# A change to a kernel

A Trainium2 kernel in raw Bass. Each change is traced through the code before it is run; then its result is given, and at the end why.

## The inputs

From the reference program:

~~~python
kernel_name = 'mk_macaron_d1_jaxref_r4_1bcb00'
_drawn_inputs = setup_inputs
def setup_inputs(seed: int=0):
    np.random.seed(seed)
    _w = jnp.asarray
    def _L0_attn_setup():
        import jax, jax.numpy as jnp
        import numpy as np
        HEADS, D_MODEL, D_V = (16, 256, 64)
        D_K = D_MODEL // HEADS
        key = jax.random.key(seed)
        k1, k2, k3, k4, k5 = jax.random.split(key, 5)
        B, T = (2, 512)
        s = 1.0 / np.sqrt(D_MODEL)
        return {'x': jax.random.normal(k1, (B, T, D_MODEL), dtype=jnp.float32), 'Wq': jax.random.normal(k2, (D_MODEL, HEADS * D_K), dtype=jnp.float32) * s, 'Wk': jax.random.normal(k3, (D_MODEL, HEADS * D_K), dtype=jnp.float32) * s, 'Wv': jax.random.normal(k4, (D_MODEL, HEADS * D_V), dtype=jnp.float32) * s, 'Wo': jax.random.normal(k5, (HEADS * D_V, D_MODEL), dtype=jnp.float32) * (1.0 / np.sqrt(HEADS * D_V))}
    _L0_attn_in = _L0_attn_setup()
    def _L0_ffn_setup():
        import jax, jax.numpy as jnp
        import numpy as np
        E = 8
        K = 2
        C = 256
        F = 512
        EPS = 1e-05
        key = jax.random.key(seed)
        ks = jax.random.split(key, 6)
        x = jax.random.normal(ks[0], (2, 256, C), dtype=jnp.float32)
        ln_gamma = 1.0 + 0.02 * jax.random.normal(ks[1], (C,), dtype=jnp.float32)
        ln_beta = 0.02 * jax.random.normal(ks[2], (C,), dtype=jnp.float32)
        gate_w = jax.random.normal(ks[3], (E, C), dtype=jnp.float32) / np.sqrt(C)
        w1 = jax.random.normal(ks[4], (E, F, C), dtype=jnp.float32) / np.sqrt(C)
        w2 = jax.random.normal(ks[5], (E, C, F), dtype=jnp.float32) / np.sqrt(F)
        return {'x': x, 'ln_gamma': ln_gamma, 'ln_beta': ln_beta, 'gate_w': gate_w, 'w1': w1, 'w2': w2}
    _L0_ffn_in = _L0_ffn_setup()
    _d = {'L0_attn_x': _L0_attn_in['x'], 'L0_attn_Wq': _L0_attn_in['Wq'], 'L0_attn_Wk': _L0_attn_in['Wk'], 'L0_attn_Wv': _L0_attn_in['Wv'], 'L0_attn_Wo': _L0_attn_in['Wo'], 'L0_ffn_ln_gamma': _L0_ffn_in['ln_gamma'], 'L0_ffn_ln_beta': _L0_ffn_in['ln_beta'], 'L0_ffn_gate_w': _L0_ffn_in['gate_w'], 'L0_ffn_w1': _L0_ffn_in['w1'], 'L0_ffn_w2': _L0_ffn_in['w2']}
    _x0 = _d['L0_attn_x']
    _d['L0_attn_x'] = jax.random.normal(jax.random.fold_in(jax.random.key(seed), 1), (8, 512, 256), dtype=_x0.dtype)
    del _x0
    return _d
def setup_inputs(seed=0):
    import zlib
    import numpy as np
    out = dict(_drawn_inputs(seed))
    spreads = {}
    factors = {'L0_ffn_ln_gamma': 10.276, 'L0_ffn_ln_beta': 9.339}
    for name, (base, spread) in spreads.items():
        noise = np.random.default_rng([zlib.crc32(name.encode()), seed]).standard_normal(out[name].shape)
        drawn = base * np.exp(spread * noise) if base else spread * noise
        out[name] = jnp.asarray(drawn.astype(out[name].dtype))
    for name, factor in factors.items():
        out[name] = (out[name] * factor).astype(out[name].dtype)
    return out
~~~

## The kernel

This version passes the check below. Parts that the changes do not touch are left out, as marked.

~~~python
from contextlib import ExitStack
import concourse.bass as bass
from concourse import mybir
ALU = mybir.AluOpType
ACT = mybir.ActivationFunctionType
AX = mybir.AxisListType
F32 = mybir.dt.float32
F32R = mybir.dt.float32r
BF16 = mybir.dt.bfloat16
I32 = mybir.dt.int32
P = 128
B, T, C = 8, 512, 256
N = B * T
NT = N // P
TB = T // P
KC = C // P
E, TOPK, F = 8, 2, 512
KF = F // P
NS = N * TOPK // P + E
EPS = 1e-5
WE = KC * F
assert WE == KF * C
HEADS, DK, DV = 16, 16, 64
NEG = -3.0e38
STAGED = 3
class Steps:
    def __init__(self, eng, sem):
        self.eng, self.sem, self.base, self.k = eng, sem, 0, 0
    def did(self, ins):
        ins.then_inc(self.sem, 1)
        self.k += 1
    def settle(self):
        self.eng.wait_ge(self.sem, self.base + self.k)
    def loop(self, start, end, per, body):
        first = self.base + self.k
        with self.eng.Fori(start, end) as i:
            self.base, self.k = i * per + (first - start * per), 0
            body(i)
            assert self.k == per, (self.k, per)
        self.base, self.k = first + (end - start) * per, 0
# ... lines 41 to 46 left out
class Core:
    QUARTERS = 4
    def __init__(self, nc, ctx, ins):
        self.nc, self.ins = nc, ins
        def sb(name, shape, dt):
            return ctx.enter_context(nc.sbuf_tensor(name, shape, dt))
        def sem(name):
            return ctx.enter_context(nc.semaphore(name))
        self.sem = sem
        psum = ctx.enter_context(nc.psum_tensor("psum", [P, 8, 512], F32))
        self.bank = [psum[:, i, :] for i in range(8)]
# ... lines 58 to 60 left out
        self.before = sb("before", [P, P], BF16)
        self.ones = sb("ones", [P, P], BF16)
        self.zeros = sb("zeros", [P, P], BF16)
        self.slot_iota = sb("slot_iota", [P, P], BF16)
        self.e_iota = sb("e_iota", [P, E], F32)
        self.token = sb("token", [P, NT], F32)
        self.fresh = sb("fresh", [P, E, NT], F32)
        self.gw = sb("gw", [P, KC, E], F32)
        self.gamma = sb("gamma", [P, KC], F32)
        self.beta = sb("beta", [P, KC], F32)
        self.beta_rep = sb("beta_rep", [P, KC, P], F32)
        self.minus_half = sb("minus_half", [P, NT], F32)
        self.pos = sb("pos", [P, NT * TOPK], I32)
        self.weight = sb("weight", [P, TOPK, NT], F32)
        self.y_pair = sb("y_pair", [P, 2, TOPK, C], F32)
        self.y_ids = sb("y_ids", [P, 2 * TOPK], I32)
        self.x_rows = [sem(f"x_loaded{q}") for q in range(self.QUARTERS)]
# ... lines 78 to 83 stand in the diff
        sp.dma_start(self.gamma[:], self.ins["gamma"]).then_inc(self.small, 16)
        sp.dma_start(self.beta[:], self.ins["beta"]).then_inc(self.small, 16)
# ... lines 86 to 89 left out
    def pool(self, pool):
        c = Steps(pool, self.const)
        c.did(pool.memset(self.minus_half[:], -0.5))
        c.did(pool.memset(self.ident[:], 0.0))
# ... lines 94 to 104 left out
        c.did(pool.affine_select(out=self.ident[:], in_=self.ident[:], compare_op=ALU.not_equal, fill=1.0,
                                 base=0, pattern=[[-1, P]], channel_multiplier=1))
        c.did(pool.affine_select(out=self.before[:], in_=self.before[:], compare_op=ALU.is_gt, fill=0.0,
                                 base=0, pattern=[[1, P]], channel_multiplier=-1))
        c.settle()
        assert c.k == self.CONSTS
    def vector(self, dve):
        dve.wait_ge(self.const, self.CONSTS)
        dve.wait_ge(self.small, 48)
        dve.memset(self.fresh[:, :, 0:1], 0.0).then_inc(self.beta_ready, 1)
        for k in range(KC):
            dve.tensor_scalar(self.beta_rep[:, k, :], self.ident[:], 0.0, self.beta[:, k:k + 1],
                              ALU.mult, ALU.add).then_inc(self.beta_ready, 1)
        dve.wait_ge(self.beta_ready, 1 + KC)
class MoeMemory:
    def __init__(self, nc, ctx):
        def sb(name, shape, dt):
            return ctx.enter_context(nc.sbuf_tensor(name, shape, dt))
        with nc.sbuf_tensor("y_gathered", [P, 2, 4, TOPK, C], F32) as yg:
# ... lines 124 to 127 left out
        self.woff = sb("woff", [P, NS], I32)
        self.ids = sb("ids", [P, NS], I32)
        self.idc = [sb(f"idc{i}", [P, 4 * TOPK], I32) for i in range(2)]
        te = [P, NT, E]
        with ExitStack() as ctx:
            self.stats = sb("stats", [P, NT // Core.QUARTERS, 6], F32)
            self.mv = sb("mv", [P, 2, NT], F32)
            self.var = sb("var_eps", [P, NT], F32)
            self.rstd = sb("rstd", [P, NT], F32)
            self.rr = sb("rr", [P, NT], F32)
            self.var2 = sb("var2_eps", [P, NT], F32)
            self.rstd2 = sb("rstd2", [P, NT], F32)
            self.xf = [sb(f"xf{i}", [P, 4, C], F32) for i in range(2)]
            self.xgt = [sb(f"xgt{i}", [P, KC, P], F32) for i in range(4)]
# ... lines 142 to 145 left out
            self.row = sb("row", [P, NT], F32)
# ... lines 147 to 158 left out
            self.slot = sb("slot", [P, NT * TOPK], F32)
            self.lane = sb("lane", [P, NT * TOPK], F32)
            self.past = sb("past", [P, NS, E], BF16)
            self.wsel = sb("wsel", [P, NS], F32)
            self.hot = [sb(f"hot{i}", [P, TOPK, P], F32R) for i in range(2)]
            self.vals = [sb(f"vals{i}", [P, TOPK, NS], F32R) for i in range(2)]
# ... lines 165 to 169 left out
            self.ht = [[sb(f"ht{i}_{x}", [P, F], F32R) for x in ("hi", "lo")] for i in range(2)]
            self.y = [sb(f"y{i}", [P, C], F32) for i in range(2)]
# ... lines 172 to 178 stand in the diff
        self.xf_d = nc.dram_tensor(f"{tag}_xf", [N, C], F32, kind="Internal")
        self.y_d = nc.dram_tensor(f"{tag}_y", [NS * P, C], F32, kind="Internal")
        def sem(name):
            return core.sem(f"{tag}_{name}")
        def two(name):
            return [sem(f"{name}{i}") for i in range(2)]
        self.staged_in = [sem(f"staged_in{i}") for i in range(STAGED)]
        self.hi_done = sem("hi_done")
        self.lo_done = sem("lo_done")
        self.dve_step = sem("dve_step")
        self.var_ready = sem("var_ready")
        self.rstd_ready = sem("rstd_ready")
        self.xf_ready = sem("xf_ready")
        self.xf_stored = two("xf_stored")
        self.xf_in_psum = sem("xf_in_psum")
# ... lines 194 to 200 left out
        self.hot_ready = sem("hot_ready")
        self.hot_used = two("hot_used")
# ... lines 203 to 210 stand in the diff
        self.xt_lo = sem("xt_lo")
        self.h_done = sem("h_done")
# ... lines 213 to 223 left out
    def sync(self, sp):
        rows = self.xf_d[:].rearrange("(t p) c -> p t c", p=P)
        with sp.Fori(0, NT // 8) as i:
            for p in range(2):
                sp.wait_ge(self.c.small, 48)
                sp.wait_ge(self.xf_ready, 8 * i + 4 * (p + 1))
                sp.dma_start(rows[:, bass.ds(8 * i + 4 * p, 4), :], self.m.xf[p][:]).then_inc(self.xf_stored[p], 16)
# ... lines 231 to 261 left out
    def pool(self, pool):
# ... lines 263 to 271 left out
        pool.wait_ge(self.var_ready, 1)
        pool.tensor_tensor(m.rstd[:], m.var[:], c.minus_half[:], ALU.pow).then_inc(self.rstd_ready, 1)
        pool.wait_ge(self.var_ready, 2)
        pool.tensor_tensor(m.rstd2[:], m.var2[:], c.minus_half[:], ALU.pow).then_inc(self.rstd_ready, 1)
        low_parts(range(self.EARLY, 2 * self.NCH))
# ... lines 277 to 279 left out
        with pool.Fori(0, NS // 2) as i:
            for p in range(2):
# ... lines 282 to 288 stand in the diff
    def wait_stored(self, eng):
        for p in range(2):
            eng.wait_ge(self.y_stored[p], 16 * (NS // 2))
    def gather_results(self, pool):
        m, c = self.m, self.c
        self.wait_stored(pool)
        with pool.Fori(0, NT // 8) as i:
            for p in range(2):
                g = 2 * i + p
                pool.wait_ge(self.yg_used[p], 4 * i)
# ... lines 299 to 305 stand in the diff
                                            in_offset=bass.IndirectOffsetOnAxis(ap=m.idc[p][:, q:q + 1], axis=0))\
                        .then_inc(self.y_back[p], 16)
    def vector(self, dve):
        m, c, bank = self.m, self.c, self.c.bank
        s = Steps(dve, self.dve_step)
        quarter = NT // c.QUARTERS
        for q in range(c.QUARTERS):
            dve.wait_ge(c.x_rows[q], 16)
            s.settle()
            for t in range(quarter):
                s.did(dve.bn_stats(m.stats[:, t, :], c.x[:, q * quarter + t, :]))
            s.settle()
            for t in range(quarter):
                s.did(dve.bn_aggr(m.mv[:, :, q * quarter + t], m.stats[:, t, :]))
        s.settle()
        dve.tensor_scalar(m.var[:], m.mv[:, 1, :], EPS, None, ALU.add).then_inc(self.var_ready, 1)
        dve.wait_ge(self.rstd_ready, 1)
        s.did(dve.tensor_tensor(m.rr[:], m.rstd[:], m.rstd[:], ALU.mult))
        s.settle()
        s.did(dve.tensor_tensor(m.rr[:], m.rr[:], m.mv[:, 1, :], ALU.mult))
        s.settle()
        dve.tensor_scalar(m.var2[:], m.rr[:], EPS, None, ALU.add).then_inc(self.var_ready, 1)
        with dve.Fori(0, NT // 8) as i:
            for p in range(2):
                dve.wait_ge(self.xf_stored[p], 16 * i)
                for q in range(4):
                    t = 8 * i + (4 * p + q)
                    dve.tensor_scalar(m.xf[p][:, q, :], c.x[:, bass.ds(t, 1), :].rearrange("p a c -> p (a c)"),
                                      m.mv[:, 0, bass.ds(t, 1)], m.rstd[:, bass.ds(t, 1)],
                                      ALU.subtract, ALU.mult).then_inc(self.xf_ready, 1)
                for q in range(4):
                    number = 8 * i + (4 * p + q)
                    dve.wait_ge(self.xf_in_psum, number + 1)
                    if p:
                        dve.wait_ge(self.scored, number - 3)
                    else:
                        dve.wait_ge(self.scored, 8 * i)
                    for k in range(KC):
                        dve.tensor_scalar(m.xgt[q][:, k, :], bank[q][:, k * P:(k + 1) * P], c.gamma[:, k:k + 1],
                                          None, ALU.mult).then_inc(self.xgt_ready, 1)
        self.route(dve, s)
        self.dve_tiles(dve)
    def route(self, dve, s):
        m, c, bank = self.m, self.c, self.c.bank
# ... lines 350 to 364 left out
        dve.sem_inc(self.shifted, 1)
# ... lines 366 to 396 left out
        for k in range(TOPK):
            do(dve.tensor_tensor(m.eq[:], m.oh[k][:], m.place[:].rearrange("p e t -> p t e"), ALU.mult))
            do(dve.tensor_reduce(m.posf[:, :, k], m.eq[:], AX.X, ALU.add))
# ... lines 400 to 402 left out
        do(dve.tensor_copy(m.slot[:], m.slot_i[:]))
        do(dve.scalar_tensor_tensor(out=m.lane[:], in0=m.slot[:], scalar=-float(P), in1=flat,
                                    op0=ALU.mult, op1=ALU.add))
        ne = [P, NS, E]
        do(dve.tensor_tensor(m.past[:], c.slot_iota[:, 0:NS].unsqueeze(2).to_broadcast(ne),
# ... lines 408 to 422 stand in the diff
        m, c = self.m, self.c
        with dve.Fori(0, NT // 8) as i:
            for p in range(2):
                dve.wait_ge(self.y_back[p], 16 * 4 * TOPK * i + 16 * 4 * TOPK)
                for k in range(TOPK):
                    if k:
                        dve.wait_ge(self.x_done, (4 * TOPK) * (2 * i + p) + 4)
                    for q in range(4):
                        t = 8 * i + (4 * p + q)
                        row = c.x[:, bass.ds(t, 1), :].rearrange("p a c -> p (a c)")
                        add = dve.scalar_tensor_tensor(out=row, in0=m.yg[p][:, q, k, :],
                                                       scalar=c.weight[:, k, bass.ds(t, 1)], in1=row,
                                                       op0=ALU.mult, op1=ALU.add)
                        add.then_inc(self.x_done, 1)
                dve.wait_ge(self.x_done, (4 * TOPK) * (2 * i + p) + 4 * TOPK)
                dve.sem_inc(self.yg_used[p], 4)
    def tensor(self, pe):
        m, c, bank, nc = self.m, self.c, self.c.bank, self.nc
        pe.wait_ge(c.const, c.CONSTS)
        pe.wait_ge(c.beta_ready, 1 + KC)
        for k in range(KC):
            nc.tensor.matmul(bank[6][:, 0:E], c.beta_rep[:, k, :], c.gw[:, k, :], start=k == 0, stop=k == KC - 1)
        def turn(i, p, q):
            pe.wait_ge(self.xf_ready, 8 * i + (4 * p + q + 1))
            for k in range(KC):
                last = nc.tensor.transpose(bank[q][:, k * P:(k + 1) * P], m.xf[p][:, q, k * P:(k + 1) * P], c.ident[:])
            last.then_inc(self.xf_in_psum, 1)
        def score(i, p, q):
            pe.wait_ge(self.xgt_ready, KC * (8 * i + (4 * p + q + 1)))
            for k in range(KC):
                last = nc.tensor.matmul(bank[7][:, bass.ds(8 * E * i + (4 * p + q) * E, E)], m.xgt[q][:, k, :],
                                        c.gw[:, k, :], start=k == 0, stop=k == KC - 1)
            last.then_inc(self.scored, 1)
# ... lines 456 to 469 left out
        pe.sem_inc(self.logits_done, 1)
        pe.wait_ge(self.chosen_ready, 1)
        flat = m.chosen[:].rearrange("p e t -> p (e t)")
        nc.tensor.matmul(bank[5][:, 0:E * NT], c.before[:], flat, start=True, stop=True)
# ... lines 474 to 486 stand in the diff
        self.pe_tiles(pe)
    @staticmethod
# ... lines 489 to 497 stand in the diff
        m, c, bank, nc = self.m, self.c, self.c.bank, self.nc
        xb, hb, tb, yb = bank[0:2], bank[2:4], bank[4:6], bank[6:8]
        def body(i, p, parts):
            j, o = 2 * i + p, 1 - p
            hidden, turn_h, turn_x, out = parts
            if hidden:
                off = pe.value_load(m.woff[0:1, bass.ds(j, 1)], min_val=0, max_val=(E - 1) * WE)
                pe.wait_ge(self.xt_lo, j + 1)
                pe.wait_ge(self.gelu_done, at_least(j - 1))
                for k in range(KC):
                    x = [m.xt[p][s][:, k * P:(k + 1) * P] for s in range(2)]
                    w = [m.w1[s][:, bass.ds(off + k * F, F)] for s in range(2)]
                    last = split_pass(nc, hb[p][:], x[0], x[1], w[0], w[1], k == 0, k == KC - 1)
                last.then_inc(self.h_done, 1)
            if turn_x:
                pe.wait_ge(self.gathered[o], 16 * (i + p) + 16)
                pe.wait_ge(self.xt_lo, at_least(j))
                for k in range(KC):
                    last = nc.tensor.transpose(xb[o][:, k * P:(k + 1) * P], m.xg[o][:, k * P:(k + 1) * P], c.ident[:])
                last.then_inc(self.xg_used[o], 1)
            if turn_h:
                pe.wait_ge(self.gelu_done, j)
                pe.wait_ge(self.ht_lo, at_least(j - 2))
                for k in range(KF):
                    last = nc.tensor.transpose(tb[o][:, k * P:(k + 1) * P], m.h[o][:, k * P:(k + 1) * P], c.ident[:])
                last.then_inc(self.h_turned, 1)
            if out:
                off = pe.value_load(m.woff[0:1, bass.ds(j - 2, 1)], min_val=0, max_val=(E - 1) * WE)
                pe.wait_ge(self.ht_lo, j - 1)
                pe.wait_ge(self.y_ready, at_least(j - 3))
                for k in range(KF):
                    h = [m.ht[p][s][:, k * P:(k + 1) * P] for s in range(2)]
                    w = [m.w2[s][:, bass.ds(off + k * C, C)] for s in range(2)]
                    last = split_pass(nc, yb[p][:, 0:C], h[0], h[1], w[0], w[1], k == 0, k == KF - 1)
                last.then_inc(self.y_done, 1)
        self.rounds(pe, body)
    def act_tiles(self, act):
        m, bank = self.m, self.c.bank
        xb, hb, tb = bank[0:2], bank[2:4], bank[4:6]
        def body(i, p, parts):
            j, o = 2 * i + p, 1 - p
            hidden, turn_h, turn_x, out = parts
            if hidden:
                act.wait_ge(self.h_done, j + 1)
                act.wait_ge(self.h_turned, at_least(j - 1))
                act.activation(m.h[p][:], hb[p][:], ACT.Gelu).then_inc(self.gelu_done, 1)
            if turn_x:
                act.wait_ge(self.xg_used[o], i + p + 1)
                act.wait_ge(self.h_done, at_least(j))
                act.activation(m.xt[o][0][:], xb[o][:, 0:C], ACT.Copy).then_inc(self.xt_hi, 1)
            if turn_h:
                act.wait_ge(self.h_turned, j)
                act.wait_ge(self.y_done, at_least(j - 2))
                act.activation(m.ht[o][0][:], tb[o][:], ACT.Copy).then_inc(self.ht_hi, 1)
        self.rounds(act, body)
    def dve_tiles(self, dve):
        m, bank = self.m, self.c.bank
        xb, tb, yb = bank[0:2], bank[4:6], bank[6:8]
        def body(i, p, parts):
            j, o = 2 * i + p, 1 - p
            hidden, turn_h, turn_x, out = parts
            if turn_x:
                dve.wait_ge(self.xt_hi, j + 2)
                dve.tensor_tensor(m.xt[o][1][:], xb[o][:, 0:C], m.xt[o][0][:].bitcast(F32), ALU.subtract)\
                   .then_inc(self.xt_lo, 1)
            if turn_h:
                dve.wait_ge(self.ht_hi, j)
                dve.tensor_tensor(m.ht[o][1][:], tb[o][:], m.ht[o][0][:].bitcast(F32), ALU.subtract)\
                   .then_inc(self.ht_lo, 1)
            if out:
                dve.wait_ge(self.y_done, j - 1)
                dve.wait_ge(self.y_stored[p], 16 * (i - 1))
                dve.tensor_copy(m.y[p][:], yb[p][:, 0:C]).then_inc(self.y_ready, 1)
# ... lines 571 to 577 left out
AT_QUERY = [10 * P, 8 * P, 4 * P, 0]
IN_ROWS = [9 * P, 7 * P, 4 * P, 0]
# ... lines 580 to 583 left out
USES_BANK = ("turn_x", "qk", "v", "out")
PAIRS = HEADS * DV // P
HALVES = 2
def steps_of_batch(first, last):
# ... lines 588 to 605 stand in the diff
        others[6] += [("v", 1, i, 0) for i in (0, 1)]
        others[7] += [("v", 1, 2, 0)]
    order = []
    def turn(d, h, u):
        return [("turn", d, h), ("copy", d, h, u)]
    for u in range(PAIRS):
        h = 2 * u
        pair = [(0, u - 2)] if u >= 2 else [] if first else [(-1, u - 2 + PAIRS)]
        before = turn(0, h - 1, u) if u else [("skip",)] if first else turn(-1, HEADS - 1, u)
        early, late = others[u][:1], others[u][1:]
        order += [("score", 0, h), ("score", 0, h + 1), *[("values", *p) for p in pair],
                  ("max", 0, h), ("max", 0, h + 1), ("exp", 0, h), ("normal", 0, h), ("exp", 0, h + 1),
                  *early, *before, *[("high", *p) for p in pair], *[("low", *p) for p in pair],
                  *late, ("normal", 0, h + 1), *turn(0, h, u), *adds.get(u, [])]
    if last:
        order += [*turn(0, HEADS - 1, PAIRS), ("skip",)]
        for pair in (PAIRS - 2, PAIRS - 1):
            order += [("values", 0, pair), ("high", 0, pair), ("low", 0, pair)]
# ... lines 624 to 630 stand in the diff
def numbered(order):
    n, other, at = 0, 0, {}
    for kind, *a in order:
        if kind in HOLDS_SET:
            at[(kind, *a)] = n
            yield n, (kind, *a)
            n += 1
        elif kind in USES_BANK:
            yield other, (kind, *a)
            other += 1
        elif kind in ("max", "exp", "normal"):
            yield at[("score", *a)], (kind, *a)
        elif kind == "copy":
            yield at[("turn", *a[:2])], (kind, *a)
        else:
            yield n, (kind, *a)
W_SIZES = {"wq": KC * HEADS * DK, "wk": KC * HEADS * DK, "wv": KC * HEADS * DV, "wo": PAIRS * C}
# ... lines 648 to 650 left out
class AttentionMemory:
    def __init__(self, nc, ctx):
        def sb(name, shape, dt):
            return ctx.enter_context(nc.sbuf_tensor(name, shape, dt))
# ... lines 655 to 659 left out
        at = 0
        views = {}
        for name, size in W_SIZES.items():
            wide = C if name == "wo" else size // KC
            views[name] = [w[:, at:at + size].rearrange("p (k n) -> p k n", n=wide) for w in self.weights]
            at += size
        self.wq, self.wk, self.wv, self.wo = views["wq"], views["wk"], views["wv"], views["wo"]
        self.q = sb("q_rows", [P, SLOTS, T], F32R)
        self.k = sb("k_rows", [P, SLOTS, T], F32R)
        self.stats = sb("a_stats", [P, TB, 6], F32)
        self.mv = sb("a_mv", [P, 2, TB], F32)
        self.var = sb("a_var", [P, TB], F32)
        self.rstd = sb("a_rstd", [P, TB], F32)
        self.xt = parts("xnt", [P, KC, T])
        shared = sb("xn_or_qk0", [P, 2, T], F32R)
        self.xn = shared[:].bitcast(F32).rearrange("p a (b c) -> p (a b) c", c=C)
        self.staged = [[shared[:, 0, :], shared[:, 1, :]], parts("qk1", [P, T])]
        self.turned = [sb(f"p_turned{i}", [P, SCORES], F32) for i in range(3)]
        self.negmax = sb("negmax", [P, TB, GH], F32)
        self.sums = sb("sums", [P, TB, GH], F32)
        self.factor = sb("factor", [P, TB], F32)
# ... lines 681 to 687 left out
class Attention:
    CONSTS = 4
    def __init__(self, core, mem, mixture):
        self.c, self.m, self.nc = core, mem, core.nc
        self.y_d = mixture.y_d
        def sem(name):
            return core.sem(f"at_{name}")
# ... lines 695 to 699 left out
        self.w_lo = sem("w_lo")
        self.const = sem("const")
# ... lines 702 to 711 stand in the diff
        self.xn_ready = sem("xn_ready")
        self.set_full = sem("set_full")
        self.set_free = two("set_free")
# ... lines 715 to 730 left out
    def before(self, counts, b):
        start, first, body, _ = counts
        return 0 if isinstance(b, int) and b < 0 else start if isinstance(b, int) and b == 0 else \
            body * b + (start + first - body)
    def batches(self, eng, walk):
        start, first, body, last = self.orders
# ... lines 737 to 741 left out
    def wait_all(self, eng):
        for s in range(2):
            eng.wait_ge(self.set_free[s], (self.before(self.held, B - 1) + self.held[-1]) // 2)
        eng.wait_ge(self.bank_free, self.before(self.used, B - 1) + self.used[-1])
    def half_held(self, b):
        return self.before([h // 2 for h in self.held], b)
    def wait_set(self, eng, b, n):
        eng.wait_ge(self.set_free[n % 2], self.half_held(b) + (n // 2 + 1))
    def wait_full(self, eng, b, n):
        eng.wait_ge(self.set_full, self.before(self.held, b) + (n + 1))
    def wait_bank(self, eng, b, n):
        eng.wait_ge(self.bank_full, self.before(self.used, b) + (n + 1))
    def wait_bank_free(self, eng, b, n):
        number = self.before(self.used, b) + n
        if not isinstance(number, int) or number:
            eng.wait_ge(self.bank_free, number)
    def pool(self, pool):
        m = self.m
        s = Steps(pool, self.const)
        s.did(pool.memset(m.ident_b[:], 0.0))
        s.did(pool.memset(m.hide_keys[:], 0.0))
        s.settle()
        s.did(pool.affine_select(out=m.ident_b[:], in_=m.ident_b[:], compare_op=ALU.not_equal, fill=1.0,
                                 base=0, pattern=[[-1, P]], channel_multiplier=1))
        s.did(pool.affine_select(out=m.hide_keys[:], in_=m.hide_keys[:], compare_op=ALU.is_ge, fill=NEG,
                                 base=0, pattern=[[-1, P]], channel_multiplier=1))
        assert s.k == self.CONSTS
        def walk(b, order):
# ... lines 770 to 776 stand in the diff
        self.batches(pool, walk)
    def gather(self, pool, b, half):
        c = self.c
        number = 2 * b + (2 + half)
        if not isinstance(number, int) or number:
            pool.wait_ge(self.x_added, 2 * TOPK * number)
# ... lines 783 to 789 stand in the diff
                .then_inc(self.y_in, 16)
    def add(self, dve, b, half):
        c = self.c
        number = 2 * b + (2 + half)
        dve.wait_ge(self.y_in, 32 * TOPK * number + 32 * TOPK)
        for k in range(TOPK):
            if k:
                dve.wait_ge(self.x_added, 2 * TOPK * number + 2)
            for q in range(2):
                t = TB * b + (TB + 2 * half + q)
                row = c.x[:, bass.ds(t, 1), :].rearrange("p a c -> p (a c)")
                dve.scalar_tensor_tensor(out=row, in0=c.y_pair[:, q, k, :], scalar=c.weight[:, k, bass.ds(t, 1)],
                                         in1=row, op0=ALU.mult, op1=ALU.add).then_inc(self.x_added, 1)
# ... lines 803 to 819 left out
    def sync(self, sp):
# ... lines 821 to 838 left out
        def walk(b, order):
            for n, (kind, *a) in numbered(order):
                if kind == "qk":
                    _, w, t = a
# ... lines 843 to 849 stand in the diff
                        load_rows(b)
        self.batches(sp, walk)
    def scalar(self, act):
        m, sets, bank = self.m, self.c.sets, self.c.bank[7]
        act.wait_ge(self.w_lo, W_CHUNKS)
        def walk(b, order):
            for n, (kind, *a) in numbered(order):
                s = sets[n % 2]
                if kind in ("turn_x", "qk", "v"):
                    self.wait_bank(act, b, n)
                if kind == "turn_x":
                    act.activation(m.xt[0][:, a[1], :], bank, ACT.Copy).then_inc(self.high_ready, 1)
                elif kind == "qk":
# ... lines 863 to 865 left out
                    act.activation(m.staged[t][0][:, 0:T], bank, ACT.Copy, scale=SCALE[w]).then_inc(self.high_ready, 1)
                elif kind == "v":
                    _, i, half = a
                    act.activation(m.v[:, i, half * T:(half + 1) * T], bank, ACT.Copy).then_inc(self.bank_free, 1)
                elif kind == "exp":
                    _, h = a
                    for k, i in enumerate(LONGEST_FIRST):
                        if k < TB - 1:
                            act.wait_ge(self.maxima, TB * (HEADS * b + h) + BANK_READ[k])
                        last = act.activation(m.rows_of(h)[:, IN_ROWS[i]:IN_ROWS[i] + (i + 1) * P],
# ... lines 876 to 878 left out
                    last.then_inc(self.set_free[n % 2], 1)
# ... lines 880 to 885 left out
                elif kind == "high":
                    d, pair = a
                    act.wait_ge(self.pv_done, PAIRS * b + (PAIRS * d + pair + 1))
                    act.activation(m.ct[0][:, pair, :], self.c.bank[6], ACT.Copy).then_inc(self.ctx_high, 1)
        self.batches(act, walk)
    def wait_turned(self, eng, b, u):
        if not isinstance(b, int) or PAIRS * b + u > 1:
            eng.wait_ge(self.pv_done, PAIRS * b + (u - 1))
    HIGHS = KC + 4
    def vector(self, dve):
        m, sets, c, bank = self.m, self.c.sets, self.c, self.c.bank[7]
        def highs(b, k):
            dve.wait_ge(self.high_ready, self.HIGHS * b + (self.HIGHS + k + 1))
        def row(b, t):
            return c.x[:, TB * b + t, :] if isinstance(b, int) else \
                c.x[:, bass.ds(TB * b + t, 1), :].rearrange("p a c -> p (a c)")
        def walk(b, order):
            k = 0
            for n, (kind, *a) in numbered(order):
                s, free = sets[n % 2], self.set_free[n % 2]
# ... lines 906 to 926 stand in the diff
                    for i in range(TB):
                        dve.tensor_scalar(m.xn[:, i, :], row(b, TB + i), m.mv[:, 0, i:i + 1], m.rstd[:, i:i + 1],
                                          ALU.subtract, ALU.mult).then_inc(self.xn_ready, 1)
                elif kind == "turn_x":
                    highs(b, k)
                    k += 1
                    dve.tensor_tensor(m.xt[1][:, a[1], :], bank, m.xt[0][:, a[1], :].bitcast(F32),
                                      ALU.subtract).then_inc(self.bank_free, 1)
                elif kind == "qk":
# ... lines 936 to 947 left out
                elif kind == "normal":
# ... lines 949 to 955 left out
                    for i in range(TB):
                        cut = slice(IN_ROWS[i], IN_ROWS[i] + (i + 1) * P)
                        last = dve.tensor_scalar(m.rows_of(h)[:, cut], m.rows_of(h)[:, cut], m.factor[:, i:i + 1],
                                                 None, ALU.mult)
                    last.then_inc(self.normal, 1)
# ... lines 961 to 966 left out
                elif kind == "low":
                    d, pair = a
                    dve.wait_ge(self.ctx_high, PAIRS * b + (PAIRS * d + pair + 1))
                    dve.tensor_tensor(m.ct[1][:, pair, :], c.bank[6], m.ct[0][:, pair, :].bitcast(F32),
                                      ALU.subtract).then_inc(self.ctx_split, 1)
                elif kind == "out":
                    d, i, _ = a
                    self.wait_bank(dve, b, n)
                    dve.tensor_tensor(row(b, TB * d + i), row(b, TB * d + i), bank[:, 0:C], ALU.add)\
                       .then_inc(self.bank_free, 1)
                elif kind == "skip":
                    dve.sem_inc(free, 1)
        self.batches(dve, walk)
        self.wait_all(dve)
    def tensor(self, pe):
        m, sets, c, nc, bank = self.m, self.c.sets, self.c, self.nc, self.c.bank[7]
        pe.wait_ge(self.w_lo, W_CHUNKS)
        pe.wait_ge(self.const, self.CONSTS)
        def score(s, q, k):
# ... lines 986 to 988 left out
            for i in LONGEST_FIRST:
                at = AT_QUERY[i] + i * P
                last = nc.tensor.matmul(s[:, at:at + P], m.ident_b[:], m.hide_keys[:], start=False, stop=True,
                                        skip_group_check=True)
            return read, last
        def head(x, h):
            at = 64 * (h % 2)
            return x[at:at + QK_ROWS, h // 2, :]
        def walk(b, order):
            for n, (kind, *a) in numbered(order):
# ... lines 999 to 1003 left out
                if kind == "turn_x":
                    pe.wait_ge(self.xn_ready, TB * (b + 2))
                    k = a[1]
                    for i in range(TB):
                        last = nc.tensor.transpose(bank[:, i * P:(i + 1) * P], m.xn[:, i, k * P:(k + 1) * P],
                                                   c.ident[:])
                elif kind == "qk":
                    _, w, t = a
                    w = (m.wq, m.wk)[w]
                    for k in range(KC):
                        last = split_pass(nc, bank, w[0][:, k, t * P:(t + 1) * P], w[1][:, k, t * P:(t + 1) * P],
                                          m.xt[0][:, k, :], m.xt[1][:, k, :], k == 0, k == KC - 1)
                elif kind == "v":
                    _, i, half = a
                    cut = slice(half * T, (half + 1) * T)
                    for k in range(KC):
                        last = split_pass(nc, bank, m.xt[0][:, k, i * P:(i + 1) * P],
                                          m.xt[1][:, k, i * P:(i + 1) * P], m.wv[0][:, k, cut], m.wv[1][:, k, cut],
                                          k == 0, k == KC - 1)
                elif kind == "score":
# ... lines 1024 to 1026 left out
                    read, last = score(s, head(m.q, h), head(m.k, h))
                    read.then_inc(self.rows_read, 1)
                elif kind == "turn":
                    d, h = a
                    pe.wait_ge(self.normal, HEADS * b + (HEADS * d + h + 1))
                    for j in range(TB):
                        for i in range(j, TB):
                            key, query = AT_KEY[j] + (i - j) * P, IN_ROWS[i] + j * P
                            last = nc.tensor.transpose(s[:, key:key + P], m.rows_of(h)[:, query:query + P], c.ident[:])
                elif kind == "values":
# ... lines 1037 to 1042 left out
                    for j in range(TB):
                        for k in range(2):
                            at = (2 * pair + k) * DV
# ... lines 1046 to 1050 left out
                elif kind == "out":
# ... lines 1052 to 1055 left out
                    for k in range(half * half_pairs, (half + 1) * half_pairs):
                        last = split_pass(nc, bank[:, 0:C], m.ct[0][:, k, cut], m.ct[1][:, k, cut], m.wo[0][:, k, :],
                                          m.wo[1][:, k, :], k % half_pairs == 0, (k + 1) % half_pairs == 0)
                elif kind == "skip":
                    last = nc.tensor.transpose(s[:, 0:P], c.ident[:], c.ident[:])
                if kind in HOLDS_SET:
                    last.then_inc(self.set_full, 1)
                elif kind in USES_BANK:
                    last.then_inc(self.bank_full, 1)
# ... lines 1065 to 1081 left out
def build(nc, ins, out):
    with ExitStack() as ctx:
# ... lines 1084 to 1088 left out
        first = Moe(core, moe_memory, "moe1")
# ... lines 1090 to 1093 left out
        after_first = first.wait_stored
        @block.sync
        def _(sp):
# ... lines 1097 to 1104 left out
            with sp.Fori(0, NT // 4) as g:
                sp.wait_ge(core.small, 48)
                sp.wait_ge(second.x_done, 4 * TOPK * g + 4 * TOPK)
                sp.dma_start(there[:, bass.ds(g * 4, 4), :], rows[:, bass.ds(g * 4, 4), :]).then_inc(stored, 16)
# ... lines 1109 to 1119 left out
        def _(act):
            first.scalar(act)
# ... lines 1122 to 1124 left out
            attention.wait_all(act)
            second.scalar(act)
        @block.vector
        def _(dve):
            core.vector(dve)
            first.vector(dve)
            after_first(dve)
            attention.vector(dve)
            second.vector(dve)
            second.combine(dve)
        @block.tensor
        def _(pe):
            first.tensor(pe)
# ... lines 1138 to 1141 left out
def kernel(**inputs):
# ... lines 1143 to 1147 left out
    ins = {name[3:]: nc.dram_tensor(name, a.shape, mybir.dt.from_np(a.dtype), kind="ExternalInput").ap()
# ... lines 1149 to 1153 left out
~~~

## The check

Each version is built for the chip and then run in the instruction-level simulator with its race detector on. The run must end, and the outputs must be finite and agree with the reference within bounds. A version can fail by a data race, a semaphore race, a deadlock, NaN or inf, wrong values, a read of memory that it has not written, or a refusal by the build. The simulator fills memory that was never written with NaN and refuses most reads of bytes that still belong to an earlier tile. The race detector takes semaphore waits and drains, with what follows from them, as order. Queue order serves between TensorE's matmuls and transposes, except in the row-tile case below; on another engine it does not order a compute instruction's write after an earlier compute instruction's read, whatever the distance. It also counts as data races, when nothing orders them, two engines on one PSUM bank and 32-partition quadrant, reads included; two matmuls from different row tiles of one tiling mode into one bank and quadrant; and two Pool instructions in which different Q7 cores both read or both write the same 16 partitions, the cores being counted from each operand's start partition. A wait on an engine's compute instruction covers its earlier compute instructions. Most reads of SBUF or PSUM bytes last written under another tensor's name are refused, padding included.

## Change 1, to the kernel above

~~~diff
--- before.py
+++ after.py
@@ -78,6 +78,7 @@
         self.small = sem("small_loaded")
         self.const = sem("const_ready")
         self.beta_ready = sem("beta_ready")
+        self.waited = sem("waited")
     CONSTS = 11
     def sync(self, sp):
         sp.dma_start(self.gw[:], self.ins["gate"]).then_inc(self.small, 16)
@@ -172,7 +173,7 @@
 class Moe:
     CH = 1024
     NCH = E * WE // CH
-    EARLY = 5
+    EARLY = 3
     def __init__(self, core, mem, tag):
         nc, self.c, self.m = core.nc, core, mem
         self.nc = nc
@@ -203,8 +204,6 @@
         self.ids_done = sem("ids_done")
         self.ids_ready = sem("ids_ready")
         self.idb_ready = sem("idb_ready")
-        self.waited = sem("waited")
-        self.dve_waited = sem("dve_waited")
         self.gathered = two("gathered")
         self.xg_used = two("xg_used")
         self.xt_hi = sem("xt_hi")
@@ -282,7 +281,7 @@
                 pool.wait_ge(self.xg_used[p], i)
                 pool.tensor_copy(m.idb[p][:], m.ids[:, bass.ds(2 * i + p, 1)]).then_inc(self.idb_ready, 1)
                 pool.wait_ge(self.idb_ready, 2 * i + (p + 1))
-                pool.sem_inc(self.waited, 1)
+                pool.sem_inc(self.c.waited, 1)
                 pool.indirect_dma_start(out=m.xg[p][:], out_offset=None, in_=self.xf_d[:],
                                         in_offset=bass.IndirectOffsetOnAxis(ap=m.idb[p][:, 0:1], axis=0))\
                     .then_inc(self.gathered[p], 16)
@@ -299,7 +298,7 @@
                 pool.tensor_copy(m.idc[p][:], c.pos[:, bass.ds(g * (4 * TOPK), 4 * TOPK)])\
                     .then_inc(self.idc_ready, 1)
                 pool.wait_ge(self.idc_ready, g + 1)
-                pool.sem_inc(self.waited, 1)
+                pool.sem_inc(self.c.waited, 1)
                 for q in range(4 * TOPK):
                     pool.indirect_dma_start(out=m.yg[p][:, q // TOPK, q % TOPK, :], out_offset=None,
                                             in_=self.y_d[:],
@@ -408,15 +407,19 @@
                              m.endt[:].unsqueeze(1).to_broadcast(ne), ALU.is_ge))
         do(dve.tensor_reduce(m.wsel[:], m.past[:], AX.X, ALU.add))
         do(dve.tensor_scalar(m.woff[:], m.wsel[:], float(E - 1), float(WE), ALU.min, ALU.mult))
-        with dve.Fori(0, NT // 2) as i:
-            for p in range(2):
-                t = 2 * i + p
-                dve.wait_ge(self.hot_used[p], i)
-                for k in range(TOPK):
-                    dve.tensor_scalar(m.hot[p][:, k, :], c.slot_iota[:], m.lane[:, bass.ds(t * TOPK + k, 1)], None,
-                                      ALU.is_equal).then_inc(self.hot_ready, 1)
-                    dve.tensor_scalar(m.vals[p][:, k, :], c.slot_iota[:, 0:NS], m.slot[:, bass.ds(t * TOPK + k, 1)],
-                                      c.token[:, bass.ds(t, 1)], ALU.is_equal, ALU.mult).then_inc(self.hot_ready, 1)
+        with dve.Fori(0, NT // 8) as n:
+            for c4 in range(4):
+                for p in range(2):
+                    i = 4 * n + c4
+                    t = 2 * i + p
+                    dve.wait_ge(self.hot_used[p], i)
+                    for k in range(TOPK):
+                        at = bass.ds(t * TOPK + k, 1)
+                        dve.tensor_scalar(m.hot[p][:, k, :], c.slot_iota[:], m.lane[:, at], None, ALU.is_equal)\
+                           .then_inc(self.hot_ready, 1)
+                        dve.tensor_scalar(m.vals[p][:, k, :], c.slot_iota[:, 0:NS], m.slot[:, at],
+                                          c.token[:, bass.ds(t, 1)], ALU.is_equal, ALU.mult)\
+                           .then_inc(self.hot_ready, 1)
         dve.wait_ge(self.ids_done, 1)
         dve.tensor_copy(m.ids[:], bank[3][:, 0:NS]).then_inc(self.ids_ready, 1)
     def combine(self, dve):
@@ -474,13 +477,13 @@
         nc.tensor.matmul(bank[4][:, 0:E * NT], c.ones[:], flat, start=True, stop=True).then_inc(self.ranked, 1)
         acc = bank[3][:, 0:NS]
         nc.tensor.matmul(acc, c.zeros[:, 0:P], c.zeros[:, 0:NS], start=True, stop=False)
-        with pe.Fori(0, NT // 2) as i:
-            for p in range(2):
-                pe.wait_ge(self.hot_ready, (2 * TOPK) * (2 * i + (p + 1)))
+        with pe.Fori(0, NT // 8) as i:
+            for n in range(8):
+                pe.wait_ge(self.hot_ready, (2 * TOPK) * (8 * i + (n + 1)))
                 for k in range(TOPK):
-                    last = nc.tensor.matmul(acc, m.hot[p][:, k, :], m.vals[p][:, k, :],
+                    last = nc.tensor.matmul(acc, m.hot[n % 2][:, k, :], m.vals[n % 2][:, k, :],
                                             start=False, stop=False)
-                last.then_inc(self.hot_used[p], 1)
+                last.then_inc(self.hot_used[n % 2], 1)
         nc.tensor.matmul(acc, c.zeros[:, 0:P], c.zeros[:, 0:NS], start=False, stop=True).then_inc(self.ids_done, 1)
         pe.wait_ge(self.lo_done, 2 * self.NCH)
         pe.wait_ge(self.ids_ready, 1)
@@ -489,9 +492,12 @@
     def rounds(eng, body):
         for j in range(-1, 4):
             body(j // 2, j % 2, (j >= 0, j >= 1, True, j >= 2))
-        with eng.Fori(2, NS // 2 - 1) as i:
-            for p in range(2):
-                body(i, p, (True, True, True, True))
+        pairs = NS // 2 - 3
+        unrolled = next(n for n in (3, 2, 1) if pairs % n == 0)
+        with eng.Fori(0, pairs // unrolled) as n:
+            for c in range(unrolled):
+                for p in range(2):
+                    body(unrolled * n + (2 + c), p, (True, True, True, True))
         for j in range(NS - 2, NS + 2):
             body(j // 2, j % 2, (j < NS, j <= NS, j + 1 < NS, True))
     def pe_tiles(self, pe):
@@ -588,18 +594,19 @@
     others = {u: [] for u in range(PAIRS)}
     adds = {0: [("add", 0)], 1: [("add", 1)]} if not last else {}
     others[0] += [("v", 0, TB - 1, 0)]
-    others[1] += [("v", 0, 0, 1)]
-    others[2] += [("v", 0, 1, 1), ("v", 0, 2, 1)]
+    others[1] += [("v", 0, 0, 1), ("v", 0, 1, 1)]
+    others[2] += [("v", 0, 2, 1)]
     others[3] += [("v", 0, 3, 1)]
     if not first:
         others[0][:0] = [("out", -1, i, 0) for i in (2, 3)]
-        others[1] += [("out", -1, i, 1) for i in (0, 1)]
-        others[2][:0] = [("out", -1, 2, 1)]
-        others[3][:0] = [("out", -1, 3, 1)]
+        others[2][:0] = [("out", -1, i, 1) for i in (0, 1)]
+        others[3][:0] = [("out", -1, 2, 1)]
+        others[4] += [("out", -1, 3, 1)]
     others[6] += [("out", 0, 0, 0)]
     others[7] += [("out", 0, 1, 0)]
     if not last:
-        others[2] += [("norm", 1)]
+        adds[1] += [("moments", 1)]
+        adds[2] = [("norm", 1)]
         others[3] += [("turn_x", 1, k) for k in range(KC)]
         others[4] += [("qk", 1, 0, t) for t in range(2)]
         others[5] += [("qk", 1, 1, t) for t in range(2)]
@@ -624,7 +631,7 @@
         order += [("out", 0, i, 0) for i in (2, 3)] + [("out", 0, i, 1) for i in range(TB)]
     return order
 def before_batches():
-    return [("add", 0), ("add", 1), ("norm", 1), *[("turn_x", 1, k) for k in range(KC)],
+    return [("add", 0), ("add", 1), ("moments", 1), ("norm", 1), *[("turn_x", 1, k) for k in range(KC)],
             *[("qk", 1, w, t) for w in range(2) for t in range(2)], *[("v", 1, i, 0) for i in range(TB - 1)]]
 def by_vector(h):
     return h % 2 == 1
@@ -702,10 +709,7 @@
         self.y_ids_ready = sem("y_ids_ready")
         self.y_in = sem("y_in")
         self.x_added = sem("x_added")
-        self.pool_waited = sem("pool_waited")
         self.stats_done = sem("stats_done")
-        self.dve_waited = sem("dve_waited")
-        self.sp_waited = sem("sp_waited")
         self.mv_done = sem("mv_done")
         self.var_ready = sem("var_ready")
         self.rstd_ready = sem("rstd_ready")
@@ -770,7 +774,7 @@
             for _, (kind, *a) in numbered(order):
                 if kind == "add":
                     self.gather(pool, b, a[0])
-                elif kind == "norm":
+                elif kind == "moments":
                     pool.wait_ge(self.var_ready, b + 2)
                     pool.tensor_tensor(m.rstd[:], m.var[:], self.c.minus_half[:, 0:TB], ALU.pow)\
                         .then_inc(self.rstd_ready, 1)
@@ -783,7 +787,7 @@
         at = TOPK * TB * b + (TOPK * TB + 2 * TOPK * half)
         pool.tensor_copy(c.y_ids[:], c.pos[:, bass.ds(at, 2 * TOPK)]).then_inc(self.y_ids_ready, 1)
         pool.wait_ge(self.y_ids_ready, number + 1)
-        pool.sem_inc(self.pool_waited, 1)
+        pool.sem_inc(self.c.waited, 1)
         for q in range(2 * TOPK):
             pool.indirect_dma_start(out=c.y_pair[:, q // TOPK, q % TOPK, :], out_offset=None, in_=self.y_d[:],
                                     in_offset=bass.IndirectOffsetOnAxis(ap=c.y_ids[:, q:q + 1], axis=0))\
@@ -843,7 +847,7 @@
                     if w == 0 and t == 0 and (not isinstance(b, int) or b >= 0):
                         for g in range(NG):
                             sp.wait_ge(self.rows_in[g], 64 * (b + 1))
-                        sp.sem_inc(self.sp_waited, 1)
+                        sp.sem_inc(self.c.waited, 1)
                     sp.wait_ge(self.bank_free, self.before(self.used, b) + (n + 1))
                     store_rows(w, t)
                     if w == 1 and t == 1:
@@ -906,21 +910,22 @@
                 if kind in ("max", "skip"):
                     self.wait_full(dve, b, n)
                 if kind == "add":
-                    if b == -1 if isinstance(b, int) else False:
+                    if isinstance(b, int) and b < 0:
                         half_chunks = W_CHUNKS // 2
                         self.dve_weights(dve, range(a[0] * half_chunks, (a[0] + 1) * half_chunks))
                     self.add(dve, b, a[0])
-                elif kind == "norm":
+                elif kind == "moments":
                     dve.wait_ge(self.x_added, 4 * TOPK * (b + 2))
-                    dve.sem_inc(self.dve_waited, 1)
+                    dve.sem_inc(self.c.waited, 1)
                     for i in range(TB):
                         dve.bn_stats(m.stats[:, i, :], row(b, TB + i)).then_inc(self.stats_done, 1)
                     dve.wait_ge(self.stats_done, TB * (b + 2))
-                    dve.sem_inc(self.dve_waited, 1)
+                    dve.sem_inc(self.c.waited, 1)
                     for i in range(TB):
                         dve.bn_aggr(m.mv[:, :, i], m.stats[:, i, :]).then_inc(self.mv_done, 1)
                     dve.wait_ge(self.mv_done, TB * (b + 2))
                     dve.tensor_scalar(m.var[:], m.mv[:, 1, :], EPS, None, ALU.add).then_inc(self.var_ready, 1)
+                elif kind == "norm":
                     dve.wait_ge(self.rstd_ready, b + 2)
                     if not isinstance(b, int) or b >= 0:
                         dve.wait_ge(self.staged_out[0], 96 * (b + 1))
~~~

### Trace

1. Hunks in order.
- `Core` gains the semaphore `waited`.
- `EARLY` goes from 5 to 3.
- `Moe` loses `waited` and `dve_waited`; two Pool `sem_inc` lines move to `self.c.waited`.
- The DVE `hot`/`vals` loop and the PE `hot` loop are unrolled to 4 trips of 8 tiles.
- `rounds` is unrolled by a divisor of `NS // 2 - 3`.
- `steps_of_batch` moves `v` and `out` steps, splits `norm` into `moments` and `norm`, and places both in `adds`; `before_batches` follows.
- `Attention` loses `pool_waited`, `dve_waited`, `sp_waited`; their increments go to `c.waited`.
- Pool's `pow` is keyed to `moments`; the DVE walk splits the branch and rewrites one condition.

2. `c.waited`. Can unordered Pool, DVE and SP increments form a semaphore race? Among `sem_inc` increments of 1 like these, a race needs a wait, an increment unordered with one, or a clear. The printed uses are all `sem_inc(self.c.waited, 1)`; no printed line waits on or clears it. Each increment sits behind its own real wait, such as `pool.wait_ge(self.idb_ready, 2 * i + (p + 1))`, and that wait stays. It is created in `Core.__init__`, before either `Moe` or `Attention` is used. No printed line still uses a removed name; whether a left-out one does cannot be seen. The semaphore count falls.

3. `EARLY = 3`. NCH = 8*1024/1024 = 8, so the second part is `range(3, 16)`; the first call is left out. Could Pool stop before `rstd`? The printed wait is `var_ready` 1, which DVE gives after `x_rows` alone. Fewer early parts only bring that wait forward, and three equals `STAGED`. No printed line contradicts the split.

4. Hot loops. NT = 32. DVE: n=0, c4=0, p=0 gives i=0, t=0; n=2, c4=1, p=1 gives i=9, t=19; n=3, c4=3, p=1 gives i=15, t=31. `wait_ge(self.hot_used[p], i)` is the old value in each case. PE: trip i=0, n=0 waits for 4; i=2, n=3 (tile 19) waits for 4*20=80; i=3, n=7 waits for 128, the total of 32*4 increments. Buffer `n % 2` equals t % 2. DVE rewrites `hot[p]` for tile t once `hot_used[p]` reaches t//2, meaning PE has read tile t-2. Every reuse is covered.

5. `rounds`. NS = 4096*2/128+8 = 72, so pairs = 33 and unrolled = 3. `Fori(0, 11)` with i = 3n+2+c gives 2, 3, 4 first, 17, 18, 19 at n=5, and 32, 33, 34 last. The old range was 2..34. The epilogue starts at j=70, i=35. The local `c` is an integer inside the static method; `body` holds its own. A wait such as `16 * (i + p) + 16` takes the same numbers. PE makes 12 `value_load` calls per loop body instead of 4; the Trainium skill states no limit on these, and no printed line shows exhaustion.

6. Moved `v`. Can act overwrite `m.v` half 1 while the previous batch still needs it? Half 1 serves pairs 4 to 7. The last previous reads, `values(-1, 7)`, come at the head of u=1, before `others[1]`. `v(0,1,1)` now comes late in u=1. Act waits for `bank_full` from a PE matmul issued after those reads; the Trainium skill's tensor-engine page has matmuls completing in program order. The `v` steps still precede `turn_x` at u=3, which rewrites `xt`. New half-1 values are first read by `values(0,4)` at u=6, after several bank uses that wait for `bank_free`. In the last batch `out(-1,3,1)` at u=4 now also waits for the freeing of `v(0,3,1)`.

7. Moved `out(-1, i, 1)`. These read `ct` pairs 4 to 7 of the previous batch, now at u=2, 2, 3 and 4. When is pair 4 overwritten? `high(0,4)` at u=6 waits for `pv_done` of `values(0,4)`, which PE runs after the u=4 out. Pairs 0 to 3 are rewritten at u=2..5, but half 1 does not read them. In the other direction, pair (-1,7) is split at u=1, before the early `out(-1,0,1)` at u=2. The exact `ctx_split` wait is left out, but moving its user later cannot make it unsatisfied.
   Two DVE adds to one row are ordered: DVE waits for `bank_full`, and PE issued that use after waiting for `bank_free` from earlier ones. So the read-modify-write of row i has its edge.

8. Bank and set numbers. `numbered` counts in the same list for every engine, and each moved step stays inside its batch. Totals in first, body and last batches are therefore unchanged, and `before(self.used, b)` keeps its meaning. No engine has a private order, and each moved step waits for steps listed earlier, so no cycle arises from the move.

9. Moments and norm. The order is: add 0 ends u=0; add 1, then moments, end u=1; norm ends u=2; turn_x is in u=3. Pool takes add, add, moments, waits for `var_ready` b+2 (1 at b=-1, 2 at b=0, 8 at b=6) and writes `rstd`. DVE norm waits for `rstd_ready` b+2, the same numbers.
   - Can `bn_aggr` overwrite `mv` while the prior norm reads it? Queue order is not enough here. `dve.wait_ge(self.x_added, 4 * TOPK * (b + 2))` includes adds issued after that norm; waiting on them covers the earlier reads.
   - `stats` is re-entered behind the same wait, and `bn_aggr` follows `stats_done`.
   - Can Pool overwrite `rstd` during the previous norm? Its `var_ready` increment comes from a DVE instruction later than that norm.
   - `var` is rewritten only after the earlier `rstd_ready` was waited for.
   - Are the x rows stable across the gap? Intervening `out` steps touch rows of d=-1 and the adds of this batch are finished; norm reads TB+i rows.
   - `xn` shares bytes with `staged[0]`; `staged_out[0]` at 96*(b+1) remains in front of the `xn` writes, and those stores need the qk step that followed the old `turn_x` reads. This buffer closes as well.

10. Ends of the schedule. For `last`, `adds` is `{}` and both additions to it sit under `if not last`; before the batches, moments directly precedes norm. `isinstance(b, int) and b < 0` selects the same b=-1. `moments` and `norm` take no bank or set in `numbered`.

11. Weighing. The riskiest new access is `bn_aggr` into `m.mv` against the earlier norm's reads, closed by the `x_added` wait; next is the later read of `ct` pairs 4 to 7, closed by the u=6 rewrite behind `pv_done`. What remains open is only left-out uses of removed names and register use. The forecast is a pass.

Verdict before the run: it passes the check (chance of passing: 87 in 100).

### Result

The version passed the check.

## Why change 1 passed

A near version deadlocked:

~~~text
DeadlockException: Deadlock detected!
simulate(): machine quiescent with 43 timeline(s) still parked — deadlock:
  core 0 I-1204: parked on SemWait { wait: SyncWait { sync_type: semaphore, id: 189, ant_name: Some("at_maxima"), wait_mode: sem_ge_reg, wait_value: None, wait_reg: Some("Activation_tmp_1201") }, receive_overhead_ns: 8 }
  core 0 I-178: parked on SemWait { wait: SyncWait { sync_type: semaphore, id: 184, ant_name: Some("at_rows_in0"), wait_mode: sem_ge_reg, wait_value: None, wait_reg: Some("SP_tmp_173") }, receive_overhead_ns: 0 }
[cut]
~~~

From that version to this one (the hunks that bear on the fault; 21 others are left out):

~~~diff
--- before.py
+++ after.py
@@ -609,6 +608,4 @@
         adds[1] += [("moments", 1)]
         adds[2] = [("norm", 1)]
-    if not first:
-        adds[5] = [("complete", -1)]
         others[3] += [("turn_x", 1, k) for k in range(KC)]
         others[4] += [("qk", 1, 0, t) for t in range(2)]
@@ -861,5 +848,5 @@
                         for g in range(NG):
                             sp.wait_ge(self.rows_in[g], 64 * (b + 1))
-                        sp.sem_inc(self.sp_waited, 1)
+                        sp.sem_inc(self.c.waited, 1)
                     sp.wait_ge(self.bank_free, self.before(self.used, b) + (n + 1))
                     store_rows(w, t)
~~~

Adding the `moments` step is safe only if each batch but the last still prepares its successor's queries, keys and values. In `steps_of_batch` the lines `adds[1] += [("moments", 1)]` and `adds[2] = [("norm", 1)]` sit under `if not last:`, and so do the `turn_x`, `qk` and `v` lines below them.

The near version put `if not first:` with `adds[5] = [("complete", -1)]` between these lines. The `turn_x`, `qk` and `v` steps after it then belonged to `if not first:`, so batch 0 had `moments` and `norm` but no `qk`. In the `sync` walk, `load_rows(b)` runs only at a `qk` step with `w == 1 and t == 1`; batch 0 therefore loaded nothing for batch 1. SP's next `qk` is in the loop, where `sp.wait_ge(self.rows_in[g], 64 * (b + 1))` asks for 128 at b=1 after one load.

The message shows SP parked on `at_rows_in0` and Activation on `at_maxima`, both with register values, which fits loop code. Likely the scores of batch 1 never ran, so no maxima came; the score waits are left out. The rule comes from the code: a wait needs an increment that some step issues. The last batch would also have received steps for a batch that does not exist (not run).

On a chip. No chip run of this version is shown, and a pass in the simulator leaves that open.

The trace in hindsight. Steps 8 to 10 decided it: one order shared by all engines, matching `moments` and `norm` counts, and the `if not last` guard. Step 10 tested the guard only for the two new entries, not for `turn_x`, `qk` and `v`, where the near version broke.

Step 3 is false in "which DVE gives after `x_rows` alone": DVE first passes `dve.wait_ge(self.const, self.CONSTS)` and `dve.wait_ge(self.small, 48)`, and for the second mixture its attention work; the conclusion stands. The recounted numbers hold: 33 pairs, 11 trips, 128 `hot_ready` increments, 12 `value_load` calls.

Step 7's row ordering and step 3's first call rest on left-out lines. The pass settles, for the simulator, the doubts on removed names and registers.

To carry over. When steps are added to a per-batch schedule under `first` and `last` conditions, list for the first, a middle and the last batch which steps each condition now governs, and check that every batch but the last still issues the `qk` steps that load its successor's rows.
